# A change to a kernel

A Trainium2 kernel in raw Bass. Each change is traced through the code before it is run; then its result is given, and at the end why.

## The inputs

From the reference program:

~~~python
kernel_name = 'mk_adaln_d1_jaxref_r4_a8c630'
_drawn_inputs = setup_inputs
def setup_inputs(seed: int=0):
    np.random.seed(seed)
    _w = jnp.asarray
    def _L0_attn_setup():
        import jax, jax.numpy as jnp
        import numpy as np
        B, S, DIM = (2, 512, 256)
        H, DH = (16, 64)
        WIN = 128
        key = jax.random.key(seed)
        k1, k2, k3 = jax.random.split(key, 3)
        x = jax.random.normal(k1, (B, S, DIM), dtype=jnp.float32)
        Wqkv = jax.random.normal(k2, (DIM, 3 * H * DH), dtype=jnp.float32) * DIM ** (-0.5)
        Wout = jax.random.normal(k3, (H * DH, DIM), dtype=jnp.float32) * (H * DH) ** (-0.5)
        return {'x': x, 'Wqkv': Wqkv, 'Wout': Wout}
    _L0_attn_in = _L0_attn_setup()
    def _L0_ffn_setup():
        import math
        import jax, jax.numpy as jnp
        import numpy as np
        B, L, D, FF, E, K = (4, 512, 256, 1024, 8, 2)
        CAPACITY_FACTOR = 1.25
        T = B * L
        CAP = math.ceil(CAPACITY_FACTOR * T * K / E)
        key = jax.random.key(seed)
        ks = jax.random.split(key, 7)
        return {'h': jax.random.normal(ks[0], (B, L, D), dtype=jnp.float32), 'gate_w': 0.02 * jax.random.normal(ks[1], (E, D), dtype=jnp.float32), 'gate_b': jnp.zeros((E,), dtype=jnp.float32), 'W1': 0.02 * jax.random.normal(ks[2], (E, D, FF), dtype=jnp.float32), 'b1': jnp.zeros((E, FF), dtype=jnp.float32), 'W2': 0.02 * jax.random.normal(ks[3], (E, FF, D), dtype=jnp.float32), 'b2': jnp.zeros((E, D), dtype=jnp.float32)}
    _L0_ffn_in = _L0_ffn_setup()
    _L0_c = _w((lambda *s: np.random.randn(*s).astype(np.float32) * 0.05)(2, 256))
    _L0_wmod = _w((lambda *s: np.random.randn(*s).astype(np.float32) * 0.05)(256, 6 * 256) * 256 ** (-0.5))
    _d = {'L0_attn_x': _L0_attn_in['x'], 'L0_attn_Wqkv': _L0_attn_in['Wqkv'], 'L0_attn_Wout': _L0_attn_in['Wout'], 'L0_ffn_gate_w': _L0_ffn_in['gate_w'], 'L0_ffn_gate_b': _L0_ffn_in['gate_b'], 'L0_ffn_W1': _L0_ffn_in['W1'], 'L0_ffn_b1': _L0_ffn_in['b1'], 'L0_ffn_W2': _L0_ffn_in['W2'], 'L0_ffn_b2': _L0_ffn_in['b2'], 'L0_c': _L0_c, 'L0_wmod': _L0_wmod}
    _x0 = _d['L0_attn_x']
    _d['L0_attn_x'] = jax.random.normal(jax.random.fold_in(jax.random.key(seed), 1), (2, 2048, 256), dtype=_x0.dtype)
    del _x0
    return _d
def setup_inputs(seed=0):
    import zlib
    import numpy as np
    out = dict(_drawn_inputs(seed))
    spreads = {'L0_ffn_gate_b': (0.0, 0.8), 'L0_ffn_b1': (0.0, 0.8), 'L0_ffn_b2': (0.0, 0.8)}
    factors = {'L0_ffn_gate_w': 5.811, 'L0_ffn_W1': 7.522, 'L0_ffn_W2': 6.024}
    for name, (base, spread) in spreads.items():
        noise = np.random.default_rng([zlib.crc32(name.encode()), seed]).standard_normal(out[name].shape)
        drawn = base * np.exp(spread * noise) if base else spread * noise
        out[name] = jnp.asarray(drawn.astype(out[name].dtype))
    for name, factor in factors.items():
        out[name] = (out[name] * factor).astype(out[name].dtype)
    return out
~~~

## The kernel

This version passes the check below. Parts that the changes do not touch are left out, as marked.

~~~python
from contextlib import ExitStack
import concourse.bass as bass
from concourse import mybir
ALU = mybir.AluOpType
ACT = mybir.ActivationFunctionType
AX = mybir.AxisListType
F32 = mybir.dt.float32
F16 = mybir.dt.float16
BF16 = mybir.dt.bfloat16
I32 = mybir.dt.int32
U32 = mybir.dt.uint32
W_SCALE = 64.0
SPLIT_PRODUCTS = ((0, 0), (0, 1), (1, 0))
MASKED = -3.0e38
P = 128
D = 256
KD = D // P
H, DH = 16, 64
PAIRS = H // 2
INNER = H * DH
CHUNK = 512
TILES = CHUNK // P
FF, E, K = 1024, 8, 2
# ... lines 24 to 30 left out
def build(nc, x_in, wqkv_in, wout_in, gate_w, gate_b, w1_in, b1_in, w2_in, b2_in, c_in, wmod_in, out):
    B, S, _ = x_in.shape
    T = B * S
    NT = T // P
    NC = T // CHUNK
# ... lines 36 to 39 left out
    NPART = ((0, 512), (512, 512), (1024, 256))
# ... lines 41 to 49 left out
    with whole:
# ... lines 51 to 64 left out
        consts, b1_loaded, stage_scaled, rows_made, y_zeroed, token_put = (
            sem(n) for n in ("consts", "b1_loaded", "stage_scaled", "rows_made", "y_zeroed", "token_put"))
# ... lines 67 to 69 left out
        def stand_ge(eng, *waits):
            ready = [(s, v if isinstance(v, int) else eng.compute_val(v)) for s, v in waits]
            if not all(isinstance(v, int) for _, v in ready):
                eng.wait_ge(consts, 2)
            for s, v in ready:
                eng.wait_ge(s, v)
        def load_expert(sp, dst, e):
            sp.dma_start(dst[:, 0, :].rearrange("p (k n) -> p k n", k=KD),
                         w1v[bass.ds(e, 1)].rearrange("e p k n -> (e p) k n")).then_inc(w_loaded, 16)
            sp.dma_start(dst[:, 1, :].rearrange("p (f n) -> p f n", f=FT),
                         w2v[bass.ds(e, 1)].rearrange("e p f n -> (e p) f n")).then_inc(w_loaded, 16)
        def at_least(eng, s, value):
            if not isinstance(value, int) or value > 0:
                eng.wait_ge(s, value)
        attn_stack = ExitStack()
        with attn_stack:
            sb = alloc(attn_stack)
            ps = lambda name, shape, dt: attn_stack.enter_context(nc.psum_tensor(name, shape, dt))
            wqkv = big[:].rearrange("p (a b c) -> p a b c", a=KD, b=2)
            wout = sb("wout", [P, PAIRS, 2, D], F16)
# ... lines 90 to 101 stand in the diff
            packed = sb("packed", [P, TILES, ROW], F16)
            token_no = sb("token_no", [P, NT], F32)
            h2T = sb("h2T", [P, 2, KD, CHUNK], F16)
            gated = sb("gated", [P, 2, D], F32)
            empty_row = sb("empty_row", [P, ROW], F16)
            zero_row = sb("zero_row", [P, 2, D], F32)
            identf = sb("identf", [P, P], F32)
            onesf = sb("onesf", [P, P], F32)
# ... lines 110 to 116 stand in the diff
            silT = sb("silT", [P, 3, KD * B], F32)
            silB = sb("silB", [P, KD * B, P], F32)
            modcol = sb("modcol", [P, 4, B], F32)
            gwT = sb("gwT", [P, KD, E], F32)
            gate16 = sb("gate16", [P, KD, 2, E], F16)
# ... lines 122 to 138 left out
            onehot = sb("onehot", [P, TILES, K, E], F16)
# ... lines 140 to 147 left out
            pt = ps("pt", [P, TILES, P], F32)
            pv = ps("pv", [P, CHUNK], F32)
            gen = [ps(f"gen{i}", [P, 512], F32) for i in range(2)]
# ... lines 151 to 168 left out
            def norm_rows(dve, tile0, dst, mv, rs, rs_sem, xn_sem, n):
                dve.wait_ge(rs_sem, n)
                for s in range(TILES):
                    op = dve.tensor_scalar(dst[:, s, :], x[:, tile0 + s, :], mv[:, s, 0:1], rs[:, 1, s:s + 1],
                                           ALU.subtract, ALU.mult)
# ... lines 174 to 179 left out
            with nc.Block() as block:
# ... lines 181 to 194 left out
                    sp.dma_start(x[:, TILES:, :], xt[:, TILES:, :]).then_inc(x_loaded, 16)
                    sp.dma_start(b1T[:].rearrange("p e f -> p (e f)"), b1_in.rearrange("e (f p) -> p (e f)", p=P),
                                 allow_slow_non_contiguous=True).then_inc(b1_loaded, 16)
# ... lines 198 to 211 stand in the diff
                              allow_small_or_imprecise_dtypes=True).then_inc(consts, 1)
                    reciprocal_std(pool, meanvar[0], rstd[0], ln_mv, ln_var, ln_rstd, 1)
                    for i in range(2, 4):
                        pool.wait_ge(split_hi, i + 1)
                        pool.tensor_tensor(stage_dst(i, 1), stage_view[i], stage_dst(i, 0), ALU.subtract).then_inc(split_lo, 1)
                @block.vector
                def _(dve):
# ... lines 219 to 223 left out
                    for r in (0, DH):
# ... lines 225 to 230 left out
                    dve.wait_ge(consts, 2)
                    dve.tensor_copy(ident16[:], identf[:])
# ... lines 233 to 239 left out
                    dve.tensor_tensor(silT[:, 0, :], silT[:, 2, :], cT[:].rearrange("p k b -> p (k b)"), ALU.mult).then_inc(sil, 1)
                    dve.wait_ge(sil, 3)
                    dve.tensor_copy(silB[:], silT[:, 0, :].unsqueeze(2).to_broadcast([P, KD * B, P])).then_inc(sil_b, 1)
                    dve.tensor_scalar(gate16[:, :, 0, :], gwT[:], W_SCALE, None, ALU.mult).then_inc(sil, 1)
# ... lines 244 to 252 left out
                    for i in range(2):
                        dve.wait_ge(split_hi, i + 1)
                        dve.scalar_tensor_tensor(stage_dst(i, 1), stage_view[i], W_SCALE, stage_dst(i, 0),
                                                 ALU.mult, ALU.subtract).then_inc(split_lo, 1)
# ... lines 257 to 281 left out
                def _(pe):
# ... lines 283 to 285 left out
                    for j in range(4):
                        for kd in range(KD):
                            mm = pe.matmul(gen[0][:, j * B:(j + 1) * B], wmod[:, kd, j * P:(j + 1) * P], silm[:, kd, :],
# ... lines 289 to 291 left out
                    for b in range(B):
                        flat = score[b][:].rearrange("p a b -> p (a b)")
                        for half in range(2):
                            for kd in range(KD):
                                mm = pe.matmul(flat[:, half * 512:(half + 1) * 512], silB[:, kd * B + b, :],
                                               wmod[:, kd, 2 * D + half * 512:2 * D + (half + 1) * 512],
                                               start=(kd == 0), stop=(kd == KD - 1))
                        mm.then_inc(mod_mm, 1)
# ... lines 300 to 302 left out
            LAG = 4
            STEPS = range(LAG, H + LAG)
            v_half = lambda half: [("v", half, s) for s in range(TILES)]
            qk_pair = lambda j: [("q", j), ("k", j)]
            HEAD_QK = sum([qk_pair(j) for j in range(PAIRS)], [])
            HEAD_V = v_half(0) + v_half(1)
            HEAD = [("ln0", 0), ("ln0", 1)] + HEAD_QK + ln_groups + HEAD_V
            def projections_at(i):
                v_tiles = {12: 0, 13: 1, 14: 2, 16: 3}
                return [("qk"[i % 2], (i - LAG) // 2)] + ([("v", 0, v_tiles[i])] if i in v_tiles else [])
            def chunk_groups(first, last):
                names = []
                for i in STEPS:
                    if not first:
                        names += {10: route_groups[0:2], 11: route_groups[2:3], 15: route_groups[3:4]}.get(i, [])
                    if i == 5 and not last:
                        names += ln_groups
                    if not last:
                        names += projections_at(i)
                return names + ([] if last else v_half(1)) + out_groups
            kinds = [HEAD, chunk_groups(True, False), chunk_groups(False, False), chunk_groups(False, True), route_groups]
            orders = [group_order(names) for names in kinds]
            def group(c, name):
                kind = 0 if isinstance(c, int) and c == -1 else 1 if isinstance(c, int) and c == 0 else \
                    4 if isinstance(c, int) and c == NC else 3 if isinstance(c, int) and c == NC - 1 else 2
                bank, before = orders[kind][0][name]
                counts = [o[1][bank] for o in orders]
                if kind >= 1:
                    before = before + counts[0]
                if kind == 2:
                    before = before + counts[1] + (c - 1) * counts[2]
                if kind >= 3:
                    before = before + counts[1] + (NC - 2) * counts[2]
                if kind == 4:
                    before = before + counts[3]
# ... lines 338 to 354 stand in the diff
            def rows_seen(eng, c):
                if isinstance(c, int) and c == NC:
                    eng.wait_ge(sent, 16 * TILES * K * (NC - 1))
                else:
                    eng.wait_ge(prev_ready, H * c + 2)
            def route_scale(eng, c):
                eng.wait_ge(r_xn, c)
                eng.tensor_tensor(h2[:], h2[:], modrow[:, batch(c - 1), 2:3, :].to_broadcast([P, TILES, D]), ALU.mult).then_inc(r_scaled, 1)
            def route_shift(eng, c):
                eng.wait_ge(r_scaled, c)
                eng.tensor_tensor(h2[:], h2[:], modrow[:, batch(c - 1), 1:2, :].to_broadcast([P, TILES, D]), ALU.add).then_inc(r_h2, 1)
            def route_low(eng, c):
                eng.wait_ge(r_pack_hi, c)
                eng.tensor_tensor(packed[:, :, D:2 * D], h2[:], packed[:, :, 0:D], ALU.subtract).then_inc(r_pack, 1)
            with nc.Block() as block:
                @block.sync
                def _(sp):
# ... lines 372 to 379 left out
                    sp.wait_ge(x2_ready, 2 * (NC - 1))
                    load_expert(sp, w32, 0)
                @block.tensor
                def _(pe):
                    def claim(c, name):
                        bank, before = group(c, name)
                        at_least(pe, gen_free[bank], before)
                        return gen[bank], gen_full[bank]
                    def ln_transposes(c, cn, label):
                        pe.wait_ge(ln_xn, cn + 1)
                        for kd in range(KD):
                            dst, full = claim(c, (label, kd))
                            for s in range(TILES):
                                mm = pe.transpose(dst[:, s * P:(s + 1) * P], xn[:, s, kd * P:(kd + 1) * P], identf[:])
                            mm.then_inc(full, 1)
                    def project_qk(c, name):
                        cn = c + 1
                        j = name[1]
                        col = j * P + (INNER if name[0] == "k" else 0)
                        if name == ("q", 0):
                            pe.wait_ge(ln_lo, cn + 1)
                        dst, full = claim(c, name)
                        n = 0
                        for a, b in SPLIT_PRODUCTS:
                            for kd in range(KD):
                                mm = pe.matmul(dst[:], wqkv[:, kd, a, col:col + P], hT[:, cn % 2, kd, b, :],
                                               start=(n == 0), stop=(n == 5))
                                n += 1
                        mm.then_inc(full, 1)
                    def project_v(c, half, tiles=range(TILES)):
                        cn = c + 1
                        for s in tiles:
                            dst, full = claim(c, ("v", half, s))
                            n = 0
                            for a, b in SPLIT_PRODUCTS:
                                for kd in range(KD):
                                    mm = pe.matmul(dst[:], hT[:, cn % 2, kd, a, s * P:(s + 1) * P],
# ... lines 417 to 419 left out
                            mm.then_inc(full, 1)
                    def scores(c, u):
                        if u >= H:
                            c, u = c + 1, u - H
                        n_unit, j, part = H * c + u, u // 2, u % 2
                        dst = score[part]
                        if part == 0:
                            if c == 0:
                                for name in qk_pair(j):
                                    bank, before = group(-1, name)
                                    pe.wait_ge(gen_free[bank], before + 1)
                            else:
                                pe.wait_ge(norm_ready, H * (c - 1) + u + 6)
                        at_least(pe, exp_done, n_unit - 1)
                        for i in range(2):
                            b = 2 * part + i
                            alone = b == 0 and c % CPB == 0
                            for n, (a, m) in enumerate(SPLIT_PRODUCTS):
                                for hd in range(2):
                                    r = DH * hd
                                    mm = pe.matmul(dst[:, 2 * hd + i, :], q[r:r + DH, j, a, b * P:(b + 1) * P],
                                                   k[r:r + DH, j, m, b * P:(b + 2) * P], start=(n == 0),
                                                   stop=(n == 2), skip_group_check=alone)
                            if alone:
                                for hd in range(2):
                                    r = DH * hd
                                    mm = pe.matmul(dst[:, 2 * hd, 0:P], first_row[r:r + DH, :], no_prev[r:r + DH, :],
                                                   start=False, stop=True, skip_group_check=True)
                        mm.then_inc(scores_done, 1)
# ... lines 449 to 455 stand in the diff
                    def weighted_values(c, u):
                        n_unit, j, part = H * c + u, u // 2, u % 2
                        pe.wait_ge(prev_ready, n_unit + 1)
                        pe.wait_ge(cur_ready, n_unit + 1)
                        if part == 0:
# ... lines 461 to 484 stand in the diff
                        for p in range(2):
                            dst, full = claim(c, ("out", p))
                            for s in range(2):
                                t = 2 * p + s
                                n = 0
                                for j in range(PAIRS):
                                    for a, b in SPLIT_PRODUCTS:
                                        mm = pe.matmul(dst[:, s * D:(s + 1) * D], attn[:, j, a, t * P:(t + 1) * P],
                                                       wout[:, j, b, :], start=(n == 0), stop=(n == 3 * PAIRS - 1))
                                        n += 1
                            mm.then_inc(full, 1)
                    def route_transposes(c):
                        pe.wait_ge(r_pack, c)
                        for part in range(2):
                            dst, full = claim(c, ("h2T", part))
                            half = dst[:].bitcast(F16)
                            for kd in range(KD):
                                for s in range(TILES):
                                    at = part * D + kd * P
                                    mm = pe.transpose(half[:, kd * CHUNK + s * P:kd * CHUNK + (s + 1) * P], packed[:, s, at:at + P], ident16[:])
                            mm.then_inc(full, 1)
                    def route_logits(c):
                        for kd in range(KD):
                            bank, before = group(c, ("h2T", kd))
                            pe.wait_ge(gen_free[bank], before + 1)
                        dst, full = claim(c, ("logits",))
                        for s in range(TILES):
                            n = 0
                            for kd in range(KD):
                                for a, b in SPLIT_PRODUCTS:
                                    mm = pe.matmul(dst[:, s * E:(s + 1) * E], h2T[:, a, kd, s * P:(s + 1) * P], gate16[:, kd, b, :],
                                                   start=(n == 0), stop=(n == 3 * KD - 1))
                                    n += 1
                        mm.then_inc(full, 1)
                    def route_counts(c):
                        pe.wait_ge(r_soft, 11 * c)
                        dst, full = claim(c, ("counts",))
                        KE = K * E
                        hot = onehot[:].rearrange("p s c e -> p s (c e)")
                        for s in range(TILES + 1):
                            last = min(s, TILES - 1)
                            for m in range(last + 1):
                                mm = pe.matmul(dst[:, s * KE:(s + 1) * KE], above16[:] if m == s else ones16[:], hot[:, m, :],
                                               start=(m == 0), stop=(m == last))
                        mm.then_inc(full, 1)
# ... lines 530 to 570 left out
                def _(act):
                    def ln_modulate(c, cn, label):
                        for kd in range(KD):
                            bank, before = group(c, (label, kd))
                            stand_ge(act, (gen_full[bank], before + 1))
                            at_least(act, ln_lo, cn)
                            b = batch(clip(cn))
                            act.activation(h32[:, kd, :], gen[bank][:], ACT.Identity,
                                           bias=modcol[:, kd, bass.ds(b, 1)], scale=modcol[:, 2 + kd, bass.ds(b, 1)])\
                               .then_inc(gen_free[bank], 1)
                    def high(c, name):
                        cn = c + 1
                        bank, before = group(c, name)
                        act.wait_ge(gen_full[bank], before + 1)
# ... lines 585 to 597 stand in the diff
                        at_least(act, pt_done, u - 1)
                        for b in range(TILES):
                            mm = act.activation(prob[:, h % 2, b, :], score[h % 2][:, b, P:], ACT.Exp, scale=DH ** -0.5,
                                                bias=negmax[:, h % 2, b:b + 1], accum_out=rowsum[:, h % 2, b:b + 1])
                        mm.then_inc(exp_done, 1)
                    def copy_probT(c, h):
# ... lines 604 to 611 stand in the diff
                            at_least(act, x2_ready, 2 * c)
                        act.activation(attn[:, j, 0, :], pv[:], ACT.Copy).then_inc(attn_hi, 1)
                    def route_pack(c):
                        act.wait_ge(r_h2, c)
                        rows_seen(act, c)
                        act.activation(packed[:, :, 0:D], h2[:], ACT.Copy).then_inc(r_pack_hi, 1)
                    def route_h2T(c):
                        for kd in range(KD):
                            bank, before = group(c, ("h2T", kd))
                            act.wait_ge(gen_full[bank], before + 1)
                            act.activation(h2T[:, kd].rearrange("p k n -> p (k n)"), gen[bank][:].bitcast(F16), ACT.Copy)\
                               .then_inc(gen_free[bank], 1)
# ... lines 624 to 626 left out
                    def chunk(c, first, last):
                        for i in STEPS:
                            if i <= H or not last:
# ... lines 630 to 637 left out
                                route_h2T(c)
                            if i == 5 and not last:
                                ln_modulate(c, c + 2, "lnT")
# ... lines 641 to 650 stand in the diff
                    for name in HEAD_QK:
                        high(-1, name)
                    ln_modulate(-1, 1, "lnT")
                    for i in range(LAG):
                        if i >= 1:
                            exponentials(0, i - 1)
# ... lines 657 to 663 stand in the diff
                    chunk(NC - 1, False, True)
                    route_pack(NC)
                    route_h2T(NC)
                    route_exp(NC)
                @block.vector
                def _(dve):
                    def clip(cn):
                        return cn % NC
                    def ln_first(cn):
                        norm_stats(dve, clip(cn) * TILES, stats[0], meanvar[0], ln_stat, ln_mv, cn + 1)
                    def ln_second(cn):
                        norm_rows(dve, clip(cn) * TILES, xn, meanvar[0], rstd[0], ln_rstd, ln_xn, cn + 1)
                    def ln_high(c, cn, label):
                        for kd in range(KD):
                            bank, before = group(c, (label, kd))
                            dve.wait_ge(gen_free[bank], before + 1)
                        dve.tensor_copy(hT[:, cn % 2, :, 0, :], h32[:]).then_inc(ln_hi, 1)
                    def low(c, name):
                        cn = c + 1
                        bank, _ = group(c, name)
# ... lines 684 to 693 stand in the diff
                        dve.wait_ge(scores_done, H * c + 2 * j + 2)
                        dve.tensor_copy(k[:, j, :, 0:P], k[:, j, :, CHUNK:]).then_inc(k_halo, 1)
# ... lines 696 to 712 stand in the diff
                        dve.copy_predicated(sc[:, :, P:], above[:].bitcast(I32).unsqueeze(1).to_broadcast([P, TILES, P]), sc[:, :, 0:P])\
                           .then_inc(merged, 1)
                    def row_max(c, h):
                        dve.wait_ge(merged, H * c + h + 1)
                        dve.reduce_max(rowmax[:, h % 2, :], score[h % 2][:, :, P:], AX.X).then_inc(maxed, 1)
                    def negate_max(c, h):
                        dve.wait_ge(maxed, H * c + h + 1)
                        dve.tensor_scalar(negmax[:, h % 2, :], rowmax[:, h % 2, :], -(DH ** -0.5), None, ALU.mult).then_inc(neg_ready, 1)
                    def invert_sum(c, h):
                        dve.wait_ge(exp_done, H * c + h + 1)
                        dve.reciprocal(rinv[:, h % 2, :], rowsum[:, h % 2, :]).then_inc(rinv_ready, 1)
                    def normalise(c, h):
                        dve.wait_ge(rinv_ready, H * c + h + 1)
                        dve.tensor_tensor(prob[:, h % 2], prob[:, h % 2], rinv[:, h % 2, :].unsqueeze(2).to_broadcast([P, TILES, P]), ALU.mult)\
                           .then_inc(norm_ready, 1)
                    def softmax_step(c, i, last):
                        new, old = i < H or not last, i >= 1 and (i <= H or not last)
# ... lines 730 to 733 left out
                    def attn_low(c, j):
                        dve.wait_ge(attn_hi, PAIRS * c + j + 1)
                        dve.tensor_tensor(attn[:, j, 1, :], pv[:], attn[:, j, 0, :], ALU.subtract).then_inc(attn_lo, 1)
                    def add_attention(c, p):
                        bank, before = group(c, ("out", p))
                        at_least(dve, x2_ready, 2 * c + p)
                        dve.wait_ge(gen_full[bank], before + 1)
                        ga = modrow[:, batch(c), 0:1, :].to_broadcast([P, 2, D])
                        dve.scalar_tensor_tensor(gated[:], gen[bank][:].rearrange("p (s d) -> p s d", s=2), 1 / W_SCALE,
                                                 ga, ALU.mult, ALU.mult).then_inc(gen_free[bank], 1)
                        dve.wait_ge(gen_free[bank], before + 1)
                        tiles = x[:, bass.ds(c * TILES + 2 * p, 2), :]
                        dve.tensor_tensor(tiles, tiles, gated[:], ALU.add).then_inc(x2_ready, 1)
# ... lines 747 to 750 left out
                    def route_softmax(c):
                        bank, before = group(c, ("logits",))
                        n = 11 * (c - 1)
                        dve.wait_ge(gen_full[bank], before + 1)
                        dve.scalar_tensor_tensor(logit[:], gen[bank][:, 0:TILES * E].rearrange("p (s e) -> p s e", e=E), 1 / W_SCALE,
                                                 gbB[:].unsqueeze(1).to_broadcast([P, TILES, E]), ALU.mult, ALU.add)\
                           .then_inc(gen_free[bank], 1)
                        dve.wait_ge(gen_free[bank], before + 1)
# ... lines 759 to 761 left out
                    def route_top(c):
# ... lines 763 to 768 left out
                        dve.tensor_tensor(logit[:], logit[:], lsum[:, 1, :].unsqueeze(2).to_broadcast([P, TILES, E]), ALU.mult).then_inc(r_soft, 1)
# ... lines 770 to 780 left out
                        for m in range(K):
                            dve.tensor_tensor(onehot[:, :, m, :], expert_no[:].unsqueeze(1).to_broadcast([P, TILES, E]),
                                              topf[:, :, m:m + 1].to_broadcast([P, TILES, E]), ALU.is_equal).then_inc(r_soft, 1)
                    def route_slots(c):
                        g = c - 1
                        n = 8 * (c - 1)
                        KE = K * E
                        bank, before = group(c, ("counts",))
                        dve.wait_ge(gen_full[bank], before + 1)
                        flat = cum[:].rearrange("p s c e -> p s (c e)")
                        cflat = carry[:].rearrange("p c e -> p (c e)")
                        dve.tensor_tensor(flat, gen[bank][:, 0:TILES * KE].rearrange("p (s n) -> p s n", n=KE),
                                          cflat.unsqueeze(1).to_broadcast([P, TILES, KE]), ALU.add).then_inc(r_count, 1)
                        dve.wait_ge(r_count, n + 1)
                        dve.tensor_tensor(cflat, cflat, gen[bank][:, TILES * KE:(TILES + 1) * KE], ALU.add).then_inc(gen_free[bank], 1)
                        dve.tensor_tensor(cum[:], cum[:], onehot[:], ALU.mult).then_inc(r_count, 1)
# ... lines 797 to 800 left out
                        dve.scalar_tensor_tensor(weight[:, bass.ds(tile0, TILES), :], pos[:], float(CAP), top[:, :, 0:K], ALU.is_lt, ALU.mult)
                        dve.tensor_scalar(drop[:], pos[:], float(CAP), FAR, ALU.is_ge, ALU.mult)
                        dve.tensor_tensor(posc[:], pos[:], choice_base[:], ALU.add).then_inc(r_count, 1)
                        dve.wait_ge(r_count, n + 4)
                        dve.scalar_tensor_tensor(slot[:], topf[:], float(K * CAP), posc[:], ALU.mult, ALU.add).then_inc(r_count, 4)
# ... lines 806 to 808 left out
                    def chunk(c, first, last):
                        for i in STEPS:
                            if i >= 6 and i % 2 == 0:
                                attn_low(c, (i - 6) // 2)
                            if not first and i == 12:
# ... lines 814 to 830 stand in the diff
                            if not first and i == 6:
                                norm_rows(dve, (c - 1) * TILES, h2, meanvar[1], rstd[1], r_rstd, r_xn, c)
# ... lines 833 to 836 left out
                            if i == 10 and not last:
                                ln_high(c, c + 2, "lnT")
# ... lines 839 to 845 stand in the diff
                        if not last:
# ... lines 847 to 853 stand in the diff
                        if n == 3:
                            dve.wait_ge(x_loaded, 16)
                            ln_first(1)
                        if n == 5:
                            ln_second(1)
# ... lines 859 to 871 stand in the diff
                    for c in range(1, NC - 1):
                        chunk(c, False, False)
                    chunk(NC - 1, False, True)
                    dve.wait_ge(x2_ready, 2 * NC)
# ... lines 876 to 885 left out
                def _(pool):
                    def ln_rstd_of(cn):
                        reciprocal_std(pool, meanvar[0], rstd[0], ln_mv, ln_var, ln_rstd, cn + 1)
# ... lines 889 to 901 stand in the diff
                            stand_ge(pool, (r_pack, c), (token_put, c), (r_send, c))
                        for s in tiles:
# ... lines 904 to 906 left out
                                    in_=packed[:, s, :], in_offset=None, bounds_check=limit, oob_is_err=False)\
                                    .then_inc(sent, 16)
# ... lines 909 to 915 stand in the diff
                                route_scale(pool, c)
                            if not first and i == 7:
# ... lines 918 to 931 left out
                    zero = pool.to_reg(0.0)
                    ln_low(0)
# ... lines 934 to 940 stand in the diff
                    chunk(NC - 1, False, True)
                    reciprocal_std(pool, meanvar[1], rstd[1], r_mv, r_var, r_rstd, NC)
# ... lines 943 to 945 left out
        with ffn_stack:
            sb = alloc(ffn_stack)
            ps = lambda name, shape, dt: ffn_stack.enter_context(nc.psum_tensor(name, shape, dt))
            w1 = sb("w1", [P, 2, KD, 2, FF], F16)
            w2 = sb("w2", [P, 2, FT, 2, D], F16)
            rows = sb("rows", [P, 2, ST, ROW], F16)
            xT = sb("xT", [P, 2, 2 * KD, ST * P], F16)
            hid = sb("hid", [P, FT, 2, ST * P], F16)
# ... lines 954 to 958 left out
            tp = [ps(f"tp{i}", [P, 2 * KD, 2, P], F16) for i in range(2)]
# ... lines 960 to 974 left out
            with nc.Block() as block:
# ... lines 976 to 1020 left out
                def _(pe):
                    def transposes(e, par):
                        pe.wait_ge(rows_loaded[par], 8 * (e - par) + 16)
                        for g in range(DG):
                            n = (par * DG + g) % 2
                            pe.wait_ge(xT_ready, DG * e + g + 1)
                            for s in range(2):
                                for m in range(2 * KD):
                                    mm = pe.transpose(tp[n][:, m, s, :], rows[:, par, 2 * g + s, m * P:(m + 1) * P], ident16[:])
                            mm.then_inc(xT_full, 1)
                    def go_up(e, par, n):
                        if n == 0:
                            pe.wait_ge(w_lo, 4 * (e + 1))
                        lo, size = NPART[n]
# ... lines 1035 to 1169 left out
        with fin_stack:
            sb = alloc(fin_stack)
            GROUP = 4
# ... lines 1173 to 1233 left out
~~~

## The check

Each version is built for the chip and then run in the instruction-level simulator with its race detector on. The run must end, and the outputs must be finite and agree with the reference within bounds. A version can fail by a data race, a semaphore race, a deadlock, NaN or inf, wrong values, a read of memory that it has not written, or a refusal by the build. The simulator fills memory that was never written with NaN and refuses most reads of bytes that still belong to an earlier tile.

## Change 1, to the kernel above

~~~diff
--- before.py
+++ after.py
@@ -90,12 +90,11 @@
             hT = sb("hT", [P, 2, KD, 2, CHUNK], F16)
             q = sb("q", [P, PAIRS, 2, CHUNK], F16)
             k = sb("k", [P, PAIRS, 2, P + CHUNK], F16)
-            v = sb("v", [P, 1 + TILES, 2, INNER], F16)
+            v = sb("v", [P, 1 + TILES, INNER], F32)
             attn = sb("attn", [P, PAIRS, 2, CHUNK], F16)
             prob = sb("prob", [P, 2, TILES, P], F32)
-            probT = sb("probT", [P, 2, 2 * TILES, P], F16)
-            probT_cur = sb("probT_cur", [P, 2, 2 * TILES, P], F16)
-            probT_prev = sb("probT_prev", [P, 2, 2 * TILES, P], F16)
+            probT = sb("probT", [P, 2, TILES, P], F32)
+            probT_split = sb("probT_split", [P, 2, TILES, 2, P], F32)
             xn = sb("xn", [P, TILES, D], F32)
             h32 = sb("h32", [P, KD, CHUNK], F32)
             h2 = sb("h2", [P, TILES, D], F32)
@@ -110,7 +109,6 @@
             ones16 = sb("ones16", [P, P], F16)
             above16 = sb("above16", [P, P], F16)
             above = sb("above", [P, P], F32)
-            keys_cur = sb("keys_cur", [P, P], F16)
             first_row = sb("first_row", [P, P], BF16)
             no_prev = sb("no_prev", [P, P], BF16)
             cT = sb("cT", [P, KD, B], F32)
@@ -198,14 +196,11 @@
                 @block.gpsimd
                 def _(pool):
                     pool.memset(onesf[:], 1.0)
-                    pool.memset(identf[:], 0.0)
-                    pool.memset(keys_cur[:], 1.0).then_inc(consts, 1)
+                    pool.memset(identf[:], 0.0).then_inc(consts, 1)
                     pool.wait_ge(consts, 1)
                     pool.affine_select(out=identf[:], in_=identf[:], pattern=[[-1, P]], compare_op=ALU.not_equal,
                                        fill=1.0, base=0, channel_multiplier=1)
                     pool.affine_select(out=above[:], in_=onesf[:], pattern=[[1, P]], compare_op=ALU.is_gt,
-                                       fill=0.0, base=0, channel_multiplier=-1)
-                    pool.affine_select(out=keys_cur[:], in_=keys_cur[:], pattern=[[1, P]], compare_op=ALU.is_ge,
                                        fill=0.0, base=0, channel_multiplier=-1)
                     pool.iota(token_no[:], pattern=[[P, NT]], base=0, channel_multiplier=1, allow_small_or_imprecise_dtypes=True)
                     pool.iota(expert_no[:], pattern=[[1, E]], base=0, channel_multiplier=0,
@@ -338,17 +333,17 @@
                 return bank, before
             gen_full = [sem(f"gen_full{i}") for i in range(2)]
             gen_free = [sem(f"gen_free{i}") for i in range(2)]
-            (scores_done, merged, maxed, neg_ready, exp_done, rinv_ready, norm_ready, lo_ready, pt_done,
+            (scores_done, merged, maxed, neg_ready, exp_done, rinv_ready, norm_ready, pt_done,
              probT_ready, cur_ready, prev_ready, pv_done, attn_hi, attn_lo, proj_hi, k_halo, v_halo) = (sem(n) for n in (
-                 "scores_done", "merged", "maxed", "neg_ready", "exp_done", "rinv_ready", "norm_ready", "lo_ready", "pt_done", "probT_ready", "cur_ready", "prev_ready", "pv_done", "attn_hi", "attn_lo",
+                 "scores_done", "merged", "maxed", "neg_ready", "exp_done", "rinv_ready", "norm_ready", "pt_done", "probT_ready", "cur_ready", "prev_ready", "pv_done", "attn_hi", "attn_lo",
                  "proj_hi", "k_halo", "v_halo"))
             x2_ready, r_stat, r_mv, r_var, r_rstd, r_xn, r_scaled, r_h2, r_pack_hi, r_pack = (
                 sem(n) for n in ("x2_ready", "r_stat", "r_mv", "r_var", "r_rstd", "r_xn", "r_scaled",
                                  "r_h2", "r_pack_hi", "r_pack"))
             r_soft, r_exp, r_count, r_send, sent = (sem(n) for n in ("r_soft", "r_exp", "r_count", "r_send", "sent"))
-            PROJ = 2 * PAIRS + 2 * TILES
+            PROJ = 2 * PAIRS
             def proj_no(c, name):
-                order = HEAD_QK + HEAD_V if isinstance(c, int) and c == 0 else [n for n in chunk_groups(False, False) if n[0] in "qkv"]
+                order = HEAD_QK if isinstance(c, int) and c == 0 else [n for n in chunk_groups(False, False) if n[0] in "qk"]
                 return c * PROJ + order.index(name) + 1
             def batch(c):
                 return c // CPB
@@ -449,7 +444,7 @@
                     def transposes(c, h):
                         u = H * c + h
                         pe.wait_ge(norm_ready, u + 1)
-                        at_least(pe, lo_ready, u)
+                        at_least(pe, probT_ready, u)
                         for b in range(TILES):
                             mm = pe.transpose(pt[:, b, :], prob[:, h % 2, b, :], identf[:])
                         mm.then_inc(pt_done, 1)
@@ -461,24 +456,21 @@
                             at_least(pe, attn_lo, PAIRS * c + j)
                         if u % (H // 2) == 0:
                             half = u // (H // 2)
-                            if c == 0:
-                                for s in range(TILES):
-                                    bank, before = group(-1, ("v", half, s))
-                                    pe.wait_ge(gen_free[bank], before + 1)
-                            elif half == 0:
-                                pe.wait_ge(attn_lo, PAIRS * c)
-                            else:
-                                pe.wait_ge(x2_ready, 2 * c)
+                            for s in range(TILES):
+                                bank, before = group(c - 1, ("v", half, s))
+                                pe.wait_ge(gen_free[bank], before + 1)
+                        for hd in range(2):
+                            r, h = DH * hd, 2 * j + hd
+                            mm = pe.matmul(pv[r:r + DH, 2 * part * P:(2 * part + 2) * P], v[:, 2 * part + 1, h * DH:(h + 1) * DH],
+                                           probT_split[:, part, 2 * hd:2 * hd + 2].rearrange("p a m q -> p (a m q)")[:, P:3 * P],
+                                           start=True, stop=False, skip_group_check=True)
                         for i in range(2):
                             b = 2 * part + i
-                            n = 0
-                            for a, m in SPLIT_PRODUCTS:
-                                for blk, pr in ((b + 1, probT_cur), (b, probT_prev)):
-                                    for hd in range(2):
-                                        r, h = DH * hd, 2 * j + hd
-                                        mm = pe.matmul(pv[r:r + DH, b * P:(b + 1) * P], v[:, blk, a, h * DH:(h + 1) * DH],
-                                                       pr[:, part, m * TILES + 2 * hd + i, :], start=(n == 0), stop=(n == 5))
-                                    n += 1
+                            for hd in range(2):
+                                r, h = DH * hd, 2 * j + hd
+                                mm = pe.matmul(pv[r:r + DH, b * P:(b + 1) * P], v[:, b + i, h * DH:(h + 1) * DH],
+                                               probT_split[:, part, 2 * hd + i, i, :], start=False, stop=True,
+                                               skip_group_check=True)
                         mm.then_inc(pv_done, 1)
                     def project_out(c):
                         pe.wait_ge(attn_lo, PAIRS * (c + 1))
@@ -585,13 +577,17 @@
                         if name[0] == "q":
                             at_least(act, scores_done, H * c + 2 * name[1] + 2)
                             dst = q[:, name[1], 0, :]
-                        elif name[0] == "k":
+                        else:
                             act.wait_ge(k_halo, PAIRS * cn + name[1] + 1)
                             dst = k[:, name[1], 0, P:]
-                        else:
-                            act.wait_ge(v_halo, 2 * cn + name[1] + 1)
-                            dst = v[:, 1 + name[2], 0, name[1] * 512:(name[1] + 1) * 512]
                         act.activation(dst, gen[bank][:], ACT.Copy, scale=1 / W_SCALE).then_inc(proj_hi, 1)
+                    def values(c, name):
+                        cn = c + 1
+                        bank, before = group(c, name)
+                        act.wait_ge(gen_full[bank], before + 1)
+                        act.wait_ge(v_halo, 2 * cn + name[1] + 1)
+                        act.activation(v[:, 1 + name[2], name[1] * 512:(name[1] + 1) * 512], gen[bank][:], ACT.Copy,
+                                       scale=1 / W_SCALE).then_inc(gen_free[bank], 1)
                     def exponentials(c, h):
                         u = H * c + h
                         act.wait_ge(neg_ready, u + 1)
@@ -604,8 +600,7 @@
                         u = H * c + h
                         act.wait_ge(pt_done, u + 1)
                         at_least(act, prev_ready, u - 1)
-                        at_least(act, cur_ready, u - 1)
-                        act.activation(probT[:, h % 2, 0:TILES], pt[:], ACT.Copy).then_inc(probT_ready, 1)
+                        act.activation(probT[:, h % 2], pt[:], ACT.Copy).then_inc(probT_ready, 1)
                     def attn_high(c, j):
                         act.wait_ge(pv_done, H * c + 2 * j + 2)
                         if j == 0:
@@ -641,10 +636,13 @@
                             if i - 2 < H or not last:
                                 copy_probT(c, i - 2)
                             for name in [] if last else projections_at(i):
-                                high(c, name)
+                                if name[0] == "v":
+                                    values(c, name)
+                                else:
+                                    high(c, name)
                         if not last:
                             for s in range(TILES):
-                                high(c, ("v", 1, s))
+                                values(c, ("v", 1, s))
                     def clip(cn):
                         return cn % NC
                     ln_modulate(-1, 0, "ln0")
@@ -657,7 +655,7 @@
                         if i >= 2:
                             copy_probT(0, i - 2)
                         for name in HEAD_V[2 * i:2 * i + 2]:
-                            high(-1, name)
+                            values(-1, name)
                     chunk(0, True, False)
                     for c in range(1, NC - 1):
                         chunk(c, False, False)
@@ -684,10 +682,8 @@
                         dve.wait_ge(proj_hi, proj_no(cn, name))
                         if name[0] == "q":
                             hi, lo = q[:, name[1], 0, :], q[:, name[1], 1, :]
-                        elif name[0] == "k":
+                        else:
                             hi, lo = k[:, name[1], 0, P:], k[:, name[1], 1, P:]
-                        else:
-                            hi, lo = (v[:, 1 + name[2], m, name[1] * 512:(name[1] + 1) * 512] for m in range(2))
                         dve.scalar_tensor_tensor(lo, gen[bank][:], 1 / W_SCALE, hi, ALU.mult, ALU.subtract)\
                            .then_inc(gen_free[bank], 1)
                     def keep_k(c, j):
@@ -696,17 +692,7 @@
                     def keep_v(c, half):
                         dve.wait_ge(pv_done, H * c + (H // 2) * (half + 1))
                         cols = slice(half * 512, (half + 1) * 512)
-                        dve.tensor_copy(v[:, 0, :, cols], v[:, TILES, :, cols]).then_inc(v_halo, 1)
-                    def prob_low(c, h):
-                        u = H * c + h
-                        dve.wait_ge(probT_ready, u + 1)
-                        dve.tensor_tensor(probT[:, h % 2, TILES:], pt[:], probT[:, h % 2, 0:TILES], ALU.subtract).then_inc(lo_ready, 1)
-                    def mask_own(c, h):
-                        u = H * c + h
-                        dve.wait_ge(lo_ready, u + 1)
-                        at_least(dve, pv_done, u - 1)
-                        dve.tensor_tensor(probT_cur[:, h % 2], probT[:, h % 2],
-                                          keys_cur[:].unsqueeze(1).to_broadcast([P, 2 * TILES, P]), ALU.mult).then_inc(cur_ready, 1)
+                        dve.tensor_copy(v[:, 0, cols], v[:, TILES, cols]).then_inc(v_halo, 1)
                     def merge(c, h):
                         sc = score[h % 2]
                         stand_ge(dve, (scores_done, H * c + h + 1))
@@ -814,17 +800,14 @@
                                 route_softmax(c)
                             if not first and i == 16:
                                 route_slots(c)
-                            if i - 3 < H or not last:
-                                prob_low(c, i - 3)
                             for name in [] if i == LAG or last else projections_at(i - 1):
-                                low(c, name)
+                                if name[0] != "v":
+                                    low(c, name)
                             if i % 2 == 0 and not last:
                                 keep_k(c, (i - LAG) // 2)
                             if i == 12 and not last:
                                 keep_v(c, 0)
                             softmax_step(c, i, last)
-                            if i - 3 < H or not last:
-                                mask_own(c, i - 3)
                             if not first and i == 4:
                                 dve.wait_ge(x2_ready, 2 * c)
                                 norm_stats(dve, (c - 1) * TILES, stats[1], meanvar[1], r_stat, r_mv, c)
@@ -839,7 +822,7 @@
                         attn_low(c, PAIRS - 1)
                         if not last:
                             keep_v(c, 1)
-                            for name in projections_at(STEPS[-1]) + v_half(1):
+                            for name in projections_at(STEPS[-1]):
                                 low(c, name)
                             ln_first(c + 3)
                         add_attention(c, 0)
@@ -847,7 +830,7 @@
                             ln_second(c + 3)
                         add_attention(c, 1)
                     dve.memset(k[:, :, :, 0:P], 0.0).then_inc(k_halo, PAIRS)
-                    dve.memset(v[:, 0, :, :], 0.0).then_inc(v_halo, 2)
+                    dve.memset(v[:, 0, :], 0.0).then_inc(v_halo, 2)
                     ln_high(-1, 0, "ln0")
                     for n, name in enumerate(HEAD_QK):
                         low(-1, name)
@@ -859,13 +842,7 @@
                     ln_high(-1, 1, "lnT")
                     ln_first(2)
                     for i in range(LAG):
-                        if i >= 3:
-                            prob_low(0, i - 3)
                         softmax_step(0, i, False)
-                        if i >= 3:
-                            mask_own(0, i - 3)
-                        for name in HEAD_V[2 * i:2 * i + 2]:
-                            low(-1, name)
                         if i == 1:
                             ln_second(2)
                     chunk(0, True, False)
@@ -889,13 +866,15 @@
                     def ln_low(cn):
                         pool.wait_ge(ln_hi, cn + 1)
                         pool.tensor_tensor(hT[:, cn % 2, :, 1, :], h32[:], hT[:, cn % 2, :, 0, :], ALU.subtract).then_inc(ln_lo, 1)
-                    def mask_previous(c, h):
+                    def split_keys(c, h):
                         u = H * c + h
-                        waits = [(lo_ready, u + 1)]
+                        waits = [(probT_ready, u + 1)]
                         if not isinstance(c, int) or u >= 2:
                             waits.append((pv_done, u - 1))
                         stand_ge(pool, *waits)
-                        pool.affine_select(out=probT_prev[:, h % 2], in_=probT[:, h % 2], pattern=[[0, 2 * TILES], [-1, P]],
+                        pool.affine_select(out=probT_split[:, h % 2, :, 1], in_=probT[:, h % 2], pattern=[[0, TILES], [-1, P]],
+                                           compare_op=ALU.is_le, fill=zero, base=0, channel_multiplier=1).then_inc(cur_ready, 1)
+                        pool.affine_select(out=probT_split[:, h % 2, :, 0], in_=probT[:, h % 2], pattern=[[0, TILES], [-1, P]],
                                            compare_op=ALU.is_gt, fill=zero, base=0, channel_multiplier=1).then_inc(prev_ready, 1)
                     def scatter(c, tiles):
                         if tiles[0] == 0:
@@ -909,7 +888,7 @@
                     def chunk(c, first, last):
                         for i in STEPS:
                             if i - 3 < H or not last:
-                                mask_previous(c, i - 3)
+                                split_keys(c, i - 3)
                             if not first and i == 5:
                                 reciprocal_std(pool, meanvar[1], rstd[1], r_mv, r_var, r_rstd, c)
                             if not first and i == 6:
@@ -934,7 +913,7 @@
                     ln_rstd_of(1)
                     ln_low(1)
                     ln_rstd_of(2)
-                    mask_previous(0, 0)
+                    split_keys(0, 0)
                     chunk(0, True, False)
                     for c in range(1, NC - 1):
                         chunk(c, False, False)
~~~

### Trace

**Step 1. The diff in order.**
- Buffers: `v` becomes `[P, 5, 1024]` F32, `probT` `[P,2,4,P]` F32, and `probT_split` `[P,2,4,2,P]` F32 replaces `probT_cur` and `probT_prev`. `keys_cur` goes, with its memset and select; the `consts` increment moves to the `identf` memset.
- `lo_ready` goes. `PROJ` becomes 16 and `proj_no` counts q and k only.
- PE: `transposes` waits on `probT_ready`. `weighted_values` waits on `gen_free` for every c and has new fp32 matmuls into `pv`.
- ACT: `values` writes `v` and increments `gen_free`. `copy_probT` loses its `cur_ready` wait.
- DVE: v lows, `prob_low` and `mask_own` go; `keep_v` and the memset are reshaped.
- Pool: `split_keys` does two selects, incrementing `cur_ready` then `prev_ready`.

**Step 2. Space.** `v` was 5·2·1024·2 = 20480 bytes and is 5·1024·4 = 20480. The three probT buffers were 3·4096 = 12288; now they take 4096 + 8192 = 12288. `keys_cur` frees 256. The total shrinks.

**Step 3. `consts`.** The memset gives 1 and the last iota gives 2. Pool waits for 1, DVE for 2. `onesf` is set by the memset before the incrementing one, and a Pool core takes its share of instruction N before N+1, so completion of the second on all cores covers the first. The counts hold.

**Step 4. Do the masks match the old ones?** The old own mask kept q − p ≥ 0. The new one keeps p − q with `is_le`, so p ≤ q. The previous mask keeps p > q as before. The outputs are `[P, 4, P]` views with step 2P, matching the input and `pattern=[[0, TILES], [-1, P]]`. The Trainium skill does not list the comparisons of this instruction; `is_le` is new here and stays a small risk.

**Step 5. Does the wide matmul pair blocks rightly?** The flattened order for a pair of tiles is (i0,prev), (i0,cur), (i1,prev), (i1,cur). The slice `P:3 * P` takes (i0,cur) and (i1,prev). With part = 1, the output columns are 256..511, tiles 2 and 3, and the stationary block is `v[:, 3]`. Tile 2 needs own block 3; tile 3 needs previous block 3. Both match. The second loop gives tile 2 block 2 with m=0 (prev) and tile 3 block 4 with m=1 (cur). All four products per head are present once. The 1/`W_SCALE` moves with `values`.

**Step 6. Written bits in `pv`.** hd=0 starts on partitions 0–63, then hd=1 on 64–127. The skill's PSUM page says `first_mm` clears the bank only on the quadrants written, so hd=1 leaves hd=0's bits. Both starts precede the `start=False` matmuls, whose 128 columns lie inside the 256 just set. Part 1's start clears bits of part 0's columns, but those sums are complete and their data stays. Every matmul has `skip_group_check=True`, the form the scores already use. The output is 256 fp32 columns, within one bank. fp32 operands on both sides already occur with `silB` and `wmod`; fp32 at output partition 64 is new, but 64 is a legal column tile.

**Step 7. `pt`, `probT` and `probT_split` reuse.** Unit u of `transposes` waits `probT_ready` ≥ u, so ACT has read unit u−1; no DVE read of `pt` remains. `copy_probT` of u waits `prev_ready` ≥ u−1, which covers Pool's second select of unit u−2. Is the first select, with `cur_ready`, also covered? Each Q7 core finishes its share of the first before starting the second, and the second completes only when all cores are done. So it is. `split_keys` of u waits `pv_done` ≥ u−1: for u=2 that is 1, unit 0's matmuls; for u=17 it is 16, unit 15's. PE waits for both `prev_ready` and `cur_ready` at n_unit+1. No second access to a slot is left open.

**Step 8. Who orders `v`?** `values(-1)` waits `v_halo` 1 or 2, met by the memset's 2. In chunk c, half 0 needs 2c+3, given by `keep_v(c, 0)`; half 1 needs 2c+4. `keep_v` waits `pv_done` for the eight units reading that half. PE reads after `gen_free` of `group(c - 1, ("v", half, s))`: kind 0 at c=0, kind 1 at c=1, kind 2 for c=2 to 7; each lists both halves. Waiting on `gen_free` also covers the halo copy, since ACT waited on `v_halo` first.

**Step 9. The removed PE waits.** `attn_lo, PAIRS * c` repeats the part-0 wait with j=0. `x2_ready, 2 * c` stood for the v lows on DVE; `attn` reuse keeps its own `x2_ready` wait in `attn_high`. Nothing is uncovered.

**Step 10. Counts.** ACT's `high` runs 16 times in the head and 16 per chunk (q0, k0, … k7), equal to `PROJ`. `low` skips v, and step 19 projects only k7. `gen_free` gets one increment per v group, now from ACT; successive groups of a bank are ordered by claim and full, so increments cannot cross.

**Step 11. Did the removed DVE work order something else?** `scores` uses `norm_ready, H * (c - 1) + u + 6` as a stand-in for the q and k lows. For j=0, k0's low runs in DVE step 6, before `normalise` of unit 5, which brings the count to 6. Still right. For `rinv` reuse, `invert_sum(u)` waits `exp_done`; that exponential waited `pt_done` u−1, so `normalise(u-2)` is complete. `negmax` and `rowsum` reuse follow from `exp_done` and `neg_ready`. `xn` reuse follows from `ln_high`'s `gen_free` waits. These chains never passed through `lo_ready`.

**Step 12. Can anything hang?** `probT_ready` comes earlier than `lo_ready` did. ACT frees v banks without DVE, and its waits on `v_halo` stand where `high` had them. PE's unit 0 needs v groups that ACT finishes in steps 12–16 of the previous chunk; unit 8 needs those after step 19. The PE schedule, lines 530 to 570, is left out, and the other changed waits only loosen.

**Step 13. Weighing.** No fault was found. The riskiest new access is the accumulation into `pv` over a start of 256 columns; it closes on the quadrant-wise clear and on both starts preceding the loop over `i`. ACT's rewrite of `probT` closes on `at_least(act, prev_ready, u - 1)`. What remains is builder acceptance of `is_le` and of the fp32 column tile. The forecast is a pass.

Verdict before the run: it passes the check (chance of passing: 85 in 100).

### Result

The version was refused by the build.

~~~text
AssertionError: affine_select: compare_op=is_le must be one of is_gt, is_ge, is_equal, not_equal, the comparisons TENSOR_SCALAR_AFFINE_SELECT encodes (neuron-cc: NCC_IXCG808 "Unimplemented ALU opcode"); for < / <= negate base, channel_multiplier and the pattern steps and use is_gt / is_ge
  line 1210, in kernel: build(nc, *args, out)
  line 862, in build: @block.gpsimd
  line 916, in _: split_keys(0, 0)
  line 875, in split_keys: pool.affine_select(out=probT_split[:, h % 2, :, 1], in_=probT[:, h % 2], pattern=[[0, TILES], [-1, P]],
~~~

## Trying a fix

The build refuses `compare_op=is_le` in `affine_select`; the encoding has only `is_gt`, `is_ge`, `is_equal` and `not_equal`. Steps 4 and 13 left this open as a risk and did not settle it. The call is the first select of `split_keys`, which change 1 added, met at `split_keys(0, 0)`. With `channel_multiplier=1` and step -1 it tests p - q <= 0, which keeps each query's own keys. A repair has to keep that set, p <= q with the diagonal, under an encodable comparison: negating both coefficients gives q - p >= 0, which is `is_ge`. The base is 0 and the `TILES` step is 0, so neither changes. The second select uses `is_gt`, and no other printed select uses `is_le`.

~~~diff
--- before.py
+++ after.py
@@ -873,6 +873,6 @@
                             waits.append((pv_done, u - 1))
                         stand_ge(pool, *waits)
-                        pool.affine_select(out=probT_split[:, h % 2, :, 1], in_=probT[:, h % 2], pattern=[[0, TILES], [-1, P]],
-                                           compare_op=ALU.is_le, fill=zero, base=0, channel_multiplier=1).then_inc(cur_ready, 1)
+                        pool.affine_select(out=probT_split[:, h % 2, :, 1], in_=probT[:, h % 2], pattern=[[0, TILES], [1, P]],
+                                           compare_op=ALU.is_ge, fill=zero, base=0, channel_multiplier=-1).then_inc(cur_ready, 1)
                         pool.affine_select(out=probT_split[:, h % 2, :, 0], in_=probT[:, h % 2], pattern=[[0, TILES], [-1, P]],
                                            compare_op=ALU.is_gt, fill=zero, base=0, channel_multiplier=1).then_inc(prev_ready, 1)
~~~

The select now tests q - p >= 0, the same form as the removed `keys_cur` mask, and the two selects still split every key exactly once. No count, wait or buffer size changes. The refusal stopped the build in the Pool block, so the fp32 matmuls at output partition 64, their accumulation in `pv` and the dropped `cur_ready` wait have not been run. Their ordering holds on recount, so a pass is expected. Chance of passing: 85 in 100.

The patched version passed the check.

The run confirms that the build takes the mirrored select and that the split matches the reference within bounds in the simulator; the patched version was not run on a chip. The pass also covers the fp32 matmuls and the dropped `cur_ready` wait, as far as the check reaches. The patch cures the fault for the check: same mask, no added wait, no part of the change given up.

## Why change 1 failed

The deciding rule, that an `affine_select` takes just the comparisons its instruction encodes, comes from the build's message. Before the change the own-block mask was built once as `keys_cur`, with the pattern and multiplier already mirrored, and `mask_own` multiplied it in; the previous-block select already used an encodable comparison.

On a chip. The build refuses this version, so no program exists and nothing reaches a chip.

The trace in hindsight. Step 4 met the deciding line. It showed that the kept set, p ≤ q, was right, then left legality open: "`is_le` is new here and stays a small risk". Step 13 named "builder acceptance of `is_le`" as remaining and still forecast a pass, ranking the `pv` accumulation as the riskier access.

The printed code held a warning though not the rule. Its affine selects use `ALU.not_equal`, `ALU.is_gt` and `ALU.is_ge` only. The removed `keys_cur` select expressed exactly this mask as `is_ge` with both signs turned, and the diff replaced that form by a comparison seen in no other printed select. The list of encoded comparisons had to be known to turn the warning into a finding.

Recounting the byte sums in step 2, the `v_halo` values in step 8 and the wide slice in step 5 gives the same numbers as the trace. The patched version keeps those lines, so its pass agrees with them.

To carry over. When a change adds or rewrites an `affine_select`, check its `compare_op` against `is_gt`, `is_ge`, `is_equal` and `not_equal` as well as checking which elements it keeps. A `<` or `<=` mask can be written with base, `channel_multiplier` and pattern steps negated and `is_gt` or `is_ge`.
